# A change to a kernel

A Trainium2 kernel in raw Bass. Each change is traced through the code before it is run; then its result is given, and at the end why.

## The inputs

The reference program's inputs, by name, type and shape:

~~~text
L0_attn_hidden_states: float32 [4, 512, 512]
L0_attn_in_proj_w: float32 [2368, 512]
L0_attn_conv_w: float32 [1280, 1, 4]
L0_attn_conv_b: float32 [1280]
L0_attn_dt_bias: float32 [64]
L0_attn_A_log: float32 [64]
L0_attn_D: float32 [64]
L0_attn_norm_w: float32 [1024]
L0_attn_out_proj_w: float32 [512, 1024]
L0_ffn_SU_ug: float32 [512]
L0_ffn_SU_dp: float32 [2048]
L0_ffn_Wscale_ug: float32 [4096]
L0_ffn_Wscale_dp: float32 [512]
L0_ffn_W_up: float32 [2048, 512]
L0_ffn_W_gate: float32 [2048, 512]
L0_ffn_W_down: float32 [512, 2048]
~~~

## The kernel

This version passes the check below. Parts that the changes do not touch are left out, as marked.

~~~python
from contextlib import ExitStack
import math
import numpy as np
import concourse.bass as bass
from concourse import mybir
F32 = mybir.dt.float32
F32R = mybir.dt.float32r
ALU = mybir.AluOpType
ACT = mybir.ActivationFunctionType
P = 128
BATCH, SEQ, HID = 4, 512, 512
TOK = BATCH * SEQ
NT = TOK // P
KH = HID // P
FF = 2048
CH = 256
NC = FF // CH
FB = FF // P
TPG = 512 // P
INTER, STATE, HEADS, HDIM = 1024, 128, 64, 16
# ... lines 21 to 26 left out
C_H, C_I4, C_I2, C_END = 0, P, 2 * P, 2 * P + HEADS
_c = np.cumsum([0, KH, FB, 1, 1, NB, 40, 10, NB, HID]).tolist()
P_SUG, P_SUD, P_ALOG, P_DTB, P_D, P_CW, P_CB, P_NW, P_WDP, P_END = _c
PASSES = ((0, 0), (0, 1), (1, 0))
def wait(eng, sem, value):
    if isinstance(value, int) and value <= 0:
        return
    eng.wait_ge(sem, value)
def run(steps):
    for _ in steps:
        pass
class Chain:
    def __init__(self, eng, sem, base=0):
        self.eng, self.sem, self.n, self.base = eng, sem, 0, base
    def done(self, ins):
        self.n += 1
        ins.then_inc(self.sem, 1)
    def sync(self):
        wait(self.eng, self.sem, self.base + self.n)
    def step(self, ins):
        self.done(ins)
        self.sync()
def program(nc, x, wug, wsc, wdn, win, wout, cst, par, out):
    ug_s = nc.dram_tensor("ug_split", [NC, P, 2 * KH * 2 * CH], F32, kind="Internal").ap()
# ... lines 51 to 53 left out
    mid_s = nc.dram_tensor("down_half", [FB, P, HID], F32, kind="Internal").ap()
    cum_m = nc.dram_tensor("cum_move", [NB, 2 * HPB, SEQ], F32, kind="Internal").ap()
    cum_s = nc.dram_tensor("cum_stay", [2, SEQ // 64, HEADS, 64], F32, kind="Internal").ap()
    with ExitStack() as ctx:
        res = ctx.enter_context(nc.sbuf_tensor("res", [P, NT, HID], F32))
        cs = ctx.enter_context(nc.sbuf_tensor("cs", [P, C_END], F32))
        pr = ctx.enter_context(nc.sbuf_tensor("pr", [P, P_WDP], F32))
        sug = ctx.enter_context(nc.sbuf_tensor("sug", [P, KH], F32))
        sud = ctx.enter_context(nc.sbuf_tensor("sud", [P, FB], F32))
        acol = ctx.enter_context(nc.sbuf_tensor("acol", [P, 1], F32))
        i2r = ctx.enter_context(nc.sbuf_tensor("i2r", [P, HEADS], F32R))
        ones = ctx.enter_context(nc.sbuf_tensor("ones", [P, P], F32))
        xn = ctx.enter_context(nc.sbuf_tensor("xn", [P, TPG, HID], F32))
        with nc.sbuf_tensor("raw", [P, 2, KH, 2 * CH], F32) as raw:
            pass
        fxT = ctx.enter_context(nc.sbuf_tensor("fxT", [P, 2, KH, SEQ], F32R))
        with nc.sbuf_tensor("draw", [P, 2, 2, HID], F32) as draw:
            pass
        wi = [ctx.enter_context(nc.sbuf_tensor(f"wi{i}", [P, 2, KH, P], F32R)) for i in range(2)]
        with nc.sbuf_tensor("last", [P, 2, HID], F32) as last:
            pass
        with nc.sbuf_tensor("parts", [P, 3, 2, HID], F32R) as parts:
            pass
        wj = [ctx.enter_context(nc.sbuf_tensor(f"wj{i}", [P, 2, KH, P], F32R)) for i in range(3)]
        xT = ctx.enter_context(nc.sbuf_tensor("xT", [P, 2, KH, SEQ], F32R))
        sc = ctx.enter_context(nc.sbuf_tensor("sc", [P, NC, 4], F32))
# ... lines 80 to 83 left out
        banks = [ctx.enter_context(nc.psum_tensor(f"bank{i}", [P, 512], F32)) for i in range(8)]
        s = dict(res=res, cs=cs, pr=pr, sug=sug, sud=sud, acol=acol, i2r=i2r, ones=ones, xn=xn, banks=banks, raw=raw, draw=draw,
                 last=last, parts=parts, fxT=fxT, wi=wi, wj=wj, xT=xT, sc=sc, gate=gate, projected=projected, wi_full=wi_full, wj_full=wj_full)
        begin(nc, s, x, wug, wsc, wdn, win, wout, cst, par, ug_s, dn_s, in_s, out_s, mid_s)
        mixer(nc, s, ug_s, dn_s, wsc, in_s, out_s, cum_m, cum_s, out)
def rsqrt(eng, ch, y, v, t, scale=1.0):
# ... lines 90 to 92 left out
    ch.done(eng.tensor_scalar(v, v, -0.5, None, ALU.mult))
# ... lines 94 to 101 left out
def normalize(dve, st, mv, xn, tiles, ch, free):
    for i, t in enumerate(tiles):
        ch.done(dve.bn_stats(st[:, i, :], t))
    yield
    yield from roots(dve, st, mv, ch)
    yield
    mean, var, d, rstd = (mv[:, i, :] for i in range(4))
    for i, t in enumerate(tiles):
        sem = free(i)
        dve.tensor_scalar(xn[:, i, :], t, mean[:, i:i + 1], rstd[:, i:i + 1], ALU.subtract, ALU.mult).then_inc(sem, 1)
def roots(dve, st, mv, ch):
    ch.sync()
    mean, var, d, rstd = (mv[:, i, :] for i in range(4))
    ch.done(dve.tensor_tensor(mean, st[:, :, 1], st[:, :, 4], ALU.add))
    ch.done(dve.tensor_tensor(var, st[:, :, 2], st[:, :, 5], ALU.add))
    ch.step(dve.tensor_tensor(d, st[:, :, 1], st[:, :, 4], ALU.subtract))
    ch.done(dve.tensor_scalar(mean, mean, 0.5, None, ALU.mult))
    ch.step(dve.scalar_tensor_tensor(d, d, 0.25, d, ALU.mult, ALU.mult))
    ch.step(dve.scalar_tensor_tensor(var, var, 1.0 / HID, d, ALU.mult, ALU.add))
    yield from rsqrt(dve, ch, rstd, var, d)
def begin(nc, s, x, wug, wsc, wdn, win, wout, cst, par, ug_s, dn_s, in_s, out_s, mid_s):
    res, cs, pr, banks, xn, sug, sud, raw, draw, last, parts, fxT, wi, wj, sc = (
        s[n] for n in "res cs pr banks xn sug sud raw draw last parts fxT wi wj sc".split())
    s_g0, s_wi, s_wj, s_in = s["gate"], s["wi_full"], s["wj_full"], s["projected"]
# ... lines 126 to 132 stand in the diff
        for key in (("dn", n // 2, n % 2), ("ug", n // 2 + 1, 2 * (n % 2)), ("ug", n // 2 + 1, 2 * (n % 2) + 1)):
            turns[key] = len(turns)
    for key in [("dn", NC - 1, 0), ("dn", NC - 1, 1)] + [("x", c, t) for c in (2, 3) for t in range(TPG)]:
        turns[key] = len(turns)
    halves, holder, freed = {}, {}, {}
    for n in range(2, UNITS - 1):
        for i, key in enumerate((("dn", n // 2, n % 2), ("ug", n // 2 + 1, 2 * (n % 2)), ("ug", n // 2 + 1, 2 * (n % 2) + 1))
# ... lines 140 to 143 left out
    with ExitStack() as ctx:
        def sb(name, shape, dt=F32):
            return ctx.enter_context(nc.sbuf_tensor(f"b_{name}", shape, dt))
        def sem(name):
            return ctx.enter_context(nc.semaphore(f"b_{name}"))
        xT = [s["xT"], sb("xT1", [P, 2, KH, SEQ], F32R)]
        turned = xT + [fxT, xT[0]]
        wu = [sb(f"wu{i}", [P, 2, KH, 2 * CH], F32R) for i in range(2)]
        wd = [sb(f"wd{i}", [P, 2, 2, HID], F32R) for i in range(2)]
        sil, hf = sb("sil", [P, 2, SEQ]), sb("hf", [P, 2, SEQ])
        hb = sb("hb", [P, 2, 2, 2, SEQ], F32R)
        t1 = sb("t1", [P, KH, 2 * CH])
        mraw = sb("mraw", [P, 2, HID])
        Hr = sb("Hr", [P, P], F32R)
# ... lines 158 to 164 stand in the diff
        s_fr, s_dr, s_mr, s_ms = ([sem(f"{n}{i}") for i in range(2)] for n in ("fr", "dr", "mr", "ms"))
        s_mhi, s_mlo, s_mlv, s_own, s_mv, s_row = (sem(n) for n in "mhi mlo mlv own mv row".split())
        s_ph, s_pl = sem("ph"), sem("pl")
        s_u, s_sil, s_h, s_hi, s_lo, s_d, s_acc = (sem(n) for n in "u sil h hi lo d acc".split())
        U, D, T = banks[0:4], banks[4:8], banks[6:8]
        H, I = cs[:, C_H:C_H + P], cs[:, C_I4:C_I4 + P]
        def ck(c):
            return slice(c * P, (c + 1) * P)
        def group_tile(i):
            if i < 8:
                return res[:, 2 * TPG + i, :]
            if i < 12:
# ... lines 177 to 183 stand in the diff
            return len([n for n in range(i) if by_vector(n)])
        def turn_bank(key):
            i = turns[key]
            return U[i % 4] if i < 8 else U[key[2]] if key[:2] == ("x", 3) else T[i % 2]
        def untransformed(key):
            kind, c, k = key
            return (raw if kind == "ug" else draw)[:, c % 2, k, :]
        def halves_of(n):
            return [key for key, at in halves.items() if at[2] == n]
        def down_bank(n, t):
            return D[t] if n < UNITS - 1 else D[t % 3]
# ... lines 195 to 201 stand in the diff
                return (("dn", c, 0),), (("dn", c, 1),), (("x", 2, 0), ("x", 2, 1)), (("x", 2, 2), ("x", 2, 3))
            if n == UNITS - 1:
                return (), (), (), ()
            return (("dn", c, g),), (("ug", c + 1, 2 * g),), (("ug", c + 1, 2 * g + 1),), ()
        def mixer_block(m):
# ... lines 207 to 214 left out
        def _(sp):
            def fetch(c):
                if c >= 4:
                    sp.wait_ge(s_pl, halves["ug", c - 2, KH - 1][0] + 1)
                elif c >= 2:
                    sp.wait_ge(s_tm, turns["ug", c - 2, KH - 1] + 1)
                sp.dma_start(raw[:, c % 2].rearrange("p k n -> p (k n)"), wug[c]).then_inc(s_fr[c % 2], 16)
# ... lines 222 to 227 left out
            def keep_up(c):
                sp.wait_ge(s_tl, turns["ug", c, KH - 1] + 1)
                sp.dma_start(ug_s[c], wu[c % 2][:].rearrange("p h k n -> p (h k n)").bitcast(F32)).then_inc(s_us, 16)
# ... lines 231 to 241 left out
            def load_ahead():
                sp.wait_ge(s_pl, len(halves))
                sp.wait_ge(s_ms[0], 16 * (BI_DT // 2 + 1))
                for i, block_at in enumerate((BI_DT, BI_B)):
                    sp.dma_start(wi[i][:].rearrange("p h k n -> p (h k n)").bitcast(F32), in_s[block_at]).then_inc(s_wi[i], 16)
                sp.wait_ge(s_tm, turns["dn", NC - 1, 1] + 1)
                sp.wait_ge(s_us, 16)
                src = ug_s[0].rearrange("p (k n) -> p k n", n=2 * CH)
# ... lines 250 to 288 stand in the diff
            fetch_down(2)
            keep_up(1)
            for c in range(1, NC):
                m = 4 * (c - 1)
                load_block(m)
                load_block(m + 1)
                for i in range(2):
                    keep_block(m + i)
# ... lines 297 to 300 left out
                if c + 3 < NC:
                    fetch(c + 3)
# ... lines 303 to 306 left out
                if c + 1 < NC:
                    keep_up(c + 1)
            sp.wait_ge(s_x, 16)
            sp.wait_ge(s_us, 16 * NC)
# ... lines 311 to 314 left out
        def _(pool):
            def butterflies(c, second):
                r = raw[:, c % 2]
                if not second:
# ... lines 319 to 329 left out
                    pool.tensor_tensor(msp[:, m % 2, 1, :], mraw[:, m % 2, :], msp[:, m % 2, 0, :].bitcast(F32),
                                       ALU.subtract).then_inc(s_mlo, 1)
            def low_half(key):
                n, slot, _ = halves[key]
# ... lines 334 to 344 stand in the diff
                if c + 2 < NC:
                    butterflies(c + 2, False)
                for g in range(2):
                    if g and c + 2 < NC:
# ... lines 349 to 355 left out
        def _(pe):
            def group_free(i):
                if by_vector(i):
                    pe.wait_ge(s_gv, scaled_before(i) + 1)
                else:
                    pe.wait_ge(s_gc, copies(i) + 1)
            def group(i):
                pe.wait_ge(s_gl[i], 16)
                if i >= 4:
                    group_free(i - 4)
                pe.matmul(banks[4 + i % 4][:], H16[:], group_tile(i), start=True, stop=True).then_inc(s_g, 1)
            def turn(key, after=0):
                kind, c, k = key
                i = turns[key]
                if 1 < after and key[:2] != ("x", 3):
                    pe.wait_ge(s_acc, TPG * (after - 1))
                if key[:2] == ("x", 3):
                    pe.wait_ge(*((s_sil, 2 * UNITS - 1 + k) if k < 2 else (s_h, 2 * UNITS - 3 + k)))
                elif i >= 10:
                    pe.wait_ge(s_tl, i - 1)
                elif i >= 8:
                    group_free(FB - 10 + i)
                elif i >= 4:
                    pe.wait_ge(s_tl, i - 3)
                to = turn_bank(key)
                if kind == "x":
                    pe.wait_ge(s_row, TPG * c + k + 1)
                    for n in range(KH):
                        ins = pe.transpose(to[:, ck(n)], xn[:, k, ck(n)], I)
                elif key in halves:
                    n, slot, _ = halves[key]
                    pe.wait_ge(s_pl, n + 1)
                    for h in range(2):
                        ins = pe.matmul(to[:], Hr[:], parts[:, slot, h, :], start=(h == 0), stop=(h == 1))
                elif kind == "ug":
                    pe.wait_ge(*((s_fb, 4 * c) if c else (s_b0, 4)))
                    ins = pe.matmul(to[:], H, raw[:, c % 2, k, :], start=True, stop=True)
                else:
                    pe.wait_ge(s_dr[c % 2], 16 * (c // 2 + 1))
                    ins = pe.matmul(to[:], H, draw[:, c % 2, k, :], start=True, stop=True)
                ins.then_inc(s_tm, 1)
            def up(n, j):
                c, g = n // 2, n % 2
                if j == 0:
                    if n < 2:
                        pe.wait_ge(s_tl, turns["x", g, TPG - 1] + 1)
                    pe.wait_ge(s_tl, turns["ug", c, KH - 1] + 1)
                wait(pe, s_sil if j < 2 else s_h, 2 * n - 1 + j % 2)
                for k in range(KH):
                    for i, (a, b) in enumerate(PASSES):
                        ins = pe.matmul(U[j][:], wu[c % 2][:, a, k, ck(j)], xT[g][:, b, k, :],
                                        start=(k == 0 and i == 0), stop=(k == KH - 1 and i == 2))
                ins.then_inc(s_u, 1)
            def turned_until(n):
                return turns["x", 2, TPG - 1] + 1 if n >= UNITS - 2 else max(turns[key] for keys in unit_turns(n + 1) for key in keys) + 1
            def gate_ahead():
# ... lines 412 to 414 left out
                for k in range(KH):
                    for i, (a, b) in enumerate(PASSES):
                        ins = pe.matmul(T[1][:], wj[0][:, a, k, :], fxT[:, b, k, :], start=(k == 0 and i == 0), stop=(k == KH - 1 and i == 2))
                ins.then_inc(s_g0, 1)
            def project_ahead():
                pe.wait_ge(s_tl, turns["x", 3, TPG - 1] + 1)
                pe.wait_ge(s_wi[0], 16)
                for k in range(KH):
                    for i, (a, b) in enumerate(PASSES):
                        ins = pe.matmul(U[0][:], wi[0][:, a, k, :], xT[0][:, b, k, :], start=(k == 0 and i == 0), stop=(k == KH - 1 and i == 2))
                ins.then_inc(s_in, 1)
            def down(n, ts=range(TPG)):
# ... lines 427 to 429 left out
                for t in ts:
# ... lines 431 to 434 left out
                    if t > 1:
                        pe.wait_ge(s_tl, turned_until(n))
                    for j in range(2):
                        for i, (a, b) in enumerate(PASSES):
# ... lines 439 to 456 stand in the diff
                    if n == 0 and j < 2:
                        for i in range(10 + 3 * j, 13 + 3 * j):
                            group(i)
                    for key in keys:
                        turn(key, n)
# ... lines 462 to 466 left out
            for t in range(0, TPG, 2):
                turn(("x", 3, t))
                turn(("x", 3, t + 1))
# ... lines 470 to 472 left out
        def _(act):
            def group(i):
                act.wait_ge(s_g, i + 1)
                act.copy(group_tile(i), banks[4 + i % 4][:]).then_inc(s_gc, 1)
            def turn(key):
                kind, c, k = key
                act.wait_ge(s_tm, turns[key] + 1)
                frm = turn_bank(key)[:]
                if kind == "x":
                    ins = act.copy(turned[c][:, 0, :, ck(k)], frm.rearrange("p (k n) -> p k n", k=KH))
                elif kind == "ug":
                    if k == 0:
                        wait(act, s_us, 16 * (c - 1))
                    ins = act.activation(wu[c % 2][:, 0, k, :], frm, ACT.Copy, scale=sug[:, k:k + 1])
                else:
                    if k == 0:
                        wait(act, s_ds, 16 * (c - 1))
# ... lines 490 to 496 stand in the diff
                    at = TPG * (0, 1, 1, 0)[c] + t
                    act.activation(xn[:, t, :], res[:, TPG * (0, 1, 2, 0)[c] + t, :], ACT.Identity,
                                   bias=mv[:, 1, at:at + 1], scale=mv[:, 3, at:at + 1]).then_inc(s_row, 1)
            def silu(n, j):
                act.wait_ge(s_u, 4 * n + j + 1)
                wait(act, s_h, 2 * n - 1 + j)
                act.activation(sil[:, j, :], U[j][:], ACT.Silu, scale=sc[:, n // 2, j:j + 1]).then_inc(s_sil, 1)
# ... lines 504 to 507 left out
            def high_block(m):
# ... lines 509 to 511 left out
                act.activation(msp[:, m % 2, 0, :], mraw[:, m % 2, :], ACT.Copy,
                               scale=1.0 if dst is in_s else pr[:, P_NW + at:P_NW + at + 1]).then_inc(s_mhi, 1)
            def high_half(key):
                kind, c, k = key
                if halves[key][0] == 0:
                    act.wait_ge(s_gs, 16 * FB)
                if freed[key]:
                    act.wait_ge(s_tm, turns[freed[key]] + 1)
                if kind == "ug":
                    act.wait_ge(s_fb, 4 * c)
# ... lines 522 to 543 stand in the diff
                    m = 4 * (n // 2 - 1) + 2 * (n % 2)
                    high_block(m)
                    high_block(m + 1)
            for n in range(UNITS - 1):
                keys = unit_turns(n)
                silu(n, 0)
                if n == 0:
                    group(11)
                    group(13)
                for key in keys[0]:
                    turn(key)
# ... lines 555 to 560 stand in the diff
                    rows(2)
                for key in keys[2]:
                    turn(key)
                for j in range(2):
                    hidden_high(n, j)
                for key in keys[3]:
                    turn(key)
# ... lines 568 to 573 left out
            rows(3, (0, 1))
            hidden_high(UNITS - 1, 0)
            rows(3, (2, 3))
            hidden_high(UNITS - 1, 1)
            for t in range(TPG):
                turn(("x", 3, t))
        @block.vector
        def _(dve):
            own = Chain(dve, s_own)
            def group(i):
                if by_vector(i):
                    dve.wait_ge(s_g, i + 1)
                    dve.tensor_tensor(group_tile(i), banks[4 + i % 4][:], wdp[:], ALU.mult).then_inc(s_gv, 1)
                else:
                    dve.wait_ge(s_gc, copies(i) + 1)
                    dve.tensor_tensor(group_tile(i), group_tile(i), wdp[:], ALU.mult).then_inc(s_gw, 1)
            def turn(key):
                kind, c, k = key
                dve.wait_ge(s_th, turns[key] + 1)
                frm = turn_bank(key)[:]
                if kind == "x":
                    ins = dve.tensor_tensor(turned[c][:, 1, :, ck(k)], frm.rearrange("p (k n) -> p k n", k=KH),
                                            turned[c][:, 0, :, ck(k)].bitcast(F32), ALU.subtract)
                elif kind == "ug":
                    to = wu[c % 2]
                    ins = dve.scalar_tensor_tensor(to[:, 1, k, :], frm, sug[:, k:k + 1], to[:, 0, k, :].bitcast(F32),
                                                   ALU.mult, ALU.subtract)
                else:
                    to = wd[c % 2]
                    ins = dve.scalar_tensor_tensor(to[:, 1, k, :], frm, sud[:, 2 * c + k:2 * c + k + 1], to[:, 0, k, :].bitcast(F32),
                                                   ALU.mult, ALU.subtract)
                ins.then_inc(s_tl, 1)
            def stats(first, count, tile):
                at = slice(first, first + count)
                return normalize(dve, st[:, at], mv[:, :, at], None, [res[:, tile + t, :] for t in range(count)], own, None)
            def bias(first, count):
                at = slice(first, first + count)
                dve.scalar_tensor_tensor(mv[:, 1, at], mv[:, 0, at], -1.0, mv[:, 3, at], ALU.mult, ALU.mult).then_inc(s_mv, 1)
            def hidden(n, j):
# ... lines 613 to 616 left out
                dve.scalar_tensor_tensor(hf[:, j, :], U[2 + j][:], sc[:, n // 2, 2 + j:3 + j], sil[:, j, :],
# ... lines 618 to 622 left out
            def add(n, ts=range(TPG)):
                for t in ts:
                    dve.wait_ge(s_d, TPG * n + t + 1)
                    r = res[:, TPG * (n % 2) + t, :]
                    dve.tensor_tensor(r, down_bank(n, t)[:], r, ALU.add).then_inc(s_acc, 1)
            def low_block(m):
                if m > NIN:
                    _, _, at = mixer_block(m)
                    nw = P_NW + at
                    dve.wait_ge(s_mhi, m + 1)
# ... lines 633 to 639 stand in the diff
            dve.tensor_copy(s["i2r"][:], cs[:, C_I2:C_I2 + HEADS]).then_inc(s_c, 1)
            dve.tensor_copy(Hr[:], H).then_inc(s_c, 1)
            dve.wait_ge(s_c, 6)
            dve.scalar_tensor_tensor(H16[:].rearrange("p (a i) -> p a i", i=PQ), H.rearrange("p (a i) -> p a i", i=PQ),
                                     cs[:, C_H + PQ - 1:C_H + PQ], eight[:].unsqueeze(1).to_broadcast([P, FB, PQ]),
# ... lines 645 to 668 stand in the diff
                    low_block(m)
                    low_block(m + 1)
            third = stats(TPG, TPG, 2 * TPG)
# ... lines 672 to 693 stand in the diff
                for key in keys[3]:
                    turn(key)
                if n:
                    add(n - 1)
                low_blocks(n)
                if n == UNITS - 4:
                    dve.wait_ge(s_x, 16)
                    next(third)
                if n == UNITS - 3:
                    dve.wait_ge(s_row, 2 * TPG)
                    next(third)
                    next(third)
                    bias(TPG, TPG)
            n = UNITS - 1
            for t in range(TPG):
                add(n - 1, (t,))
                dve.wait_ge(s_acc, TPG * (n - 1) + t + 1)
                own.done(dve.bn_stats(st[:, t, :], res[:, t, :]))
            run(roots(dve, st[:, 0:TPG], mv[:, :, 0:TPG], own))
            bias(0, TPG)
# ... lines 714 to 718 left out
            turn(("x", 3, 0))
            turn(("x", 3, 1))
            add(n, (0, 1))
            turn(("x", 3, 2))
            turn(("x", 3, 3))
            add(n, (2, 3))
def mixer(nc, s, ug_s, dn_s, wsc, in_s, out_s, cum_m, cum_s, out):
    res, cs, pr, banks, ones, acol, i2r, xn, xT, fxT, win, wj, sc = (
        s[n] for n in "res cs pr banks ones acol i2r xn xT fxT wi wj sc".split())
# ... lines 728 to 741 left out
    with ExitStack() as ctx:
        def sb(name, shape, dt=F32):
            return ctx.enter_context(nc.sbuf_tensor(f"m_{name}", shape, dt))
        def sem(name):
            return ctx.enter_context(nc.semaphore(f"ms_{name}"))
        st, mv = sb("st", [P, 2, TPG, 6]), sb("mv", [P, 2, 4, TPG])
# ... lines 748 to 755 left out
        dg, iac = sb("dg", [HEADS, NS - 1, HEADS]), sb("iac", [HEADS, HEADS])
        Bt = sb("Bt", [P, NPC, STATE])
        dd = sb("dd", [P, 2, NPC, HEADS])
        dc = sb("dc", [P, (NS - 1) * HEADS])
# ... lines 760 to 764 left out
        ex, y = sb("ex", [P, SEQ]), sb("y", [P, 2, SEQ])
# ... lines 766 to 770 left out
        (s_xn, s_tr, s_xhi, s_xlo, s_pev, s_rw, s_cv, s_xcv, s_e, s_ln, s_cu, s_ah, s_ce, s_xe, s_w,
         s_nu, s_dw, s_dt, s_as, s_dg, s_G, s_B, s_D, s_gt, s_bt, s_dd, s_X, s_xp, s_A, s_L,
         s_xd, s_mv, s_mp, s_Y, s_S, s_st, s_O, s_E, s_ex, s_y, s_z, s_yf, s_ss, s_yh, s_yl, s_V, s_v,
         s_op, s_oa, s_fin, s_own, s_po, s_z0, s_c0, s_sq, s_kp, s_ix, s_ld, s_wo, s_wd, s_out) = (sem(n) for n in (
             "xn tr xhi xlo pev rw cv xcv e ln cu ah ce xe w nu dw dt as dg G B D gt bt dd X xp A L "
             "xd mv mp Y S st O E ex y z yf ss yh yl V v op oa fin own po z0 c0 sq kp ix ld wo wd out").split())
        s_fxn, s_ftr, s_fxhi, s_fxlo, s_u, s_sil, s_h, s_hi, s_lo, s_d, s_acc = (
            sem(f"f{n}") for n in "xn tr xhi xlo u sil h hi lo d acc".split())
        s_ms, s_fs, s_iw, s_dgx, s_dc = sem("ms"), sem("fs"), sem("iw"), sem("dgx"), sem("dc")
        PB, A, Y, X, S, F = banks[0], banks[1], banks[2], banks[3], banks[4:6], banks[6:8]
        O = S[0]
        I = cs[:, C_I4:C_I4 + P]
        def ck(c):
            return slice(c * P, (c + 1) * P)
        def unit(at, n):
            return cs[0:ROWS, C_I4 + at:C_I4 + at + n]
# ... lines 787 to 808 left out
        def tiles(q):
            q = q if q < BATCH else beside(q)
            return [res[:, TPG * q + i, :] for i in range(TPG)]
# ... lines 812 to 825 left out
        def _(sp):
# ... lines 827 to 848 left out
            def keep(q):
                sp.wait_ge(s_as, q + 1)
                for l in range(2):
                    src = aS[HEADS * l:HEADS * (l + 1), :].bitcast(F32)
# ... lines 853 to 873 left out
            for q in range(ITEMS):
# ... lines 875 to 915 left out
                if q >= 2:
                    g = beside(q)
                    for t in range(TPG):
                        sp.wait_ge(s_acc, TPG * (NC * (q + 1) - 1) + t + 1)
                        sp.dma_start(out[g * SEQ + t * P:g * SEQ + (t + 1) * P], res[:, TPG * g + t, :]).then_inc(s_out, 16)
            sp.wait_ge(s_out, 16 * TPG * BATCH)
        @block.tensor
        def _(pe):
            def in_proj(q, n, half=None):
# ... lines 925 to 946 left out
                else:
                    in_part(to, w, range(KH)).then_inc(s_in, 1)
            def in_part(to, w, ks):
                for k in ks:
                    for i, (a, b) in enumerate(PASSES):
                        ins = pe.matmul(to[:], w[:, a, k, :], xT[:, b, k, :], start=(k == 0 and i == 0), stop=(k == KH - 1 and i == 2))
                return ins
            def turn_tile(q, i):
# ... lines 955 to 959 left out
                for k in range(KH):
                    ins = pe.transpose(PB[:, ck(k)], xn[:, i % 2, ck(k)], I)
                ins.then_inc(s_tr, 1)
            def beside_turn(i, t):
# ... lines 964 to 973 left out
                else:
                    pe.wait_ge(s_ex, NB * mixed)
                for k in range(KH):
                    ins = pe.transpose(beside_bank(i, t)[:, ck(k)], beside_tile(i, t)[:, ck(k)], I)
                ins.then_inc(s_ftr, 1)
            def half_up(n, to, ks=range(KH)):
# ... lines 980 to 988 left out
                for k in ks:
                    for i, (a, b) in enumerate(PASSES):
                        ins = pe.matmul(to[:], w[:, a, k, :], frm[:, b, k, :], start=(k == 0 and i == 0), stop=(k == KH - 1 and i == 2))
# ... lines 992 to 1063 left out
            def x_rows(q, b):
# ... lines 1065 to 1067 left out
                else:
                    pe.wait_ge(s_ex, NB * q + b)
# ... lines 1070 to 1072 left out
            def ydiag(q, b):
# ... lines 1074 to 1076 left out
                pe.wait_ge(s_mv, NB * q + b + 1)
# ... lines 1078 to 1117 left out
            def ends_out(q):
# ... lines 1119 to 1122 left out
                pe.matmul(A[:, 0:(NS - 1) * HEADS], ones[0:HEADS, :], dg[:].rearrange("p k h -> p (k h)"),
                          start=True, stop=True).then_inc(s_dgx, 1)
            def turn_d(q):
                pe.wait_ge(s_w, q + 1)
                wait(pe, s_y, NB * q)
                for i, rows in enumerate((dtf, de)):
                    for k in range(NPC):
                        at = HEADS * (NPC * i + k)
                        ins = pe.transpose(Y[:, at:at + HEADS], rows[0:HEADS, ck(k)], cs[0:HEADS, C_I4:C_I4 + HEADS])
# ... lines 1132 to 1251 left out
        def _(act):
            def raw(q, n, col):
# ... lines 1254 to 1257 left out
                act.activation(cv[:], bank_of(q, at)[:], ACT.Identity, scale=pr[:, w + 3:w + 4],
                               bias=pr[:, P_CB + col:P_CB + col + 1]).then_inc(s_rw, 1)
# ... lines 1260 to 1262 left out
            def b_silu(q):
                wait(act, s_mv, NB * q)
# ... lines 1265 to 1277 left out
            def turn_tile(q, i):
                act.wait_ge(s_tr, TPG * (q - 1) + i + 1)
                act.wait_ge(s_in, NIN * q)
                act.copy(xT[:, 0, :, ck(i)], PB[:].rearrange("p (k n) -> p k n", k=KH)).then_inc(s_xhi, 1)
            def beside_turn(i, t):
                act.wait_ge(s_ftr, before_item(i) + t + 1)
                act.wait_ge(s_u, 2 * NC * min(i, BATCH))
                act.copy(fxT[:, 0, :, ck(t)], beside_bank(i, t)[:].rearrange("p (k n) -> p k n", k=KH)).then_inc(s_fxhi, 1)
            def silu(at, j):
                act.wait_ge(s_g, 2 * at + j + 1)
                wait(act, s_lo, 2 * at - 1 + j)
                act.activation(hf[:, j, :], F[1][:], ACT.Silu, scale=sc[:, at % NC, j:j + 1]).then_inc(s_sil, 1)
# ... lines 1290 to 1300 left out
            def times(q, b):
                act.wait_ge(s_E, NB * q + b + 1)
                wait(act, s_yf, NB * q + b)
                act.activation(ex[:], X[:], ACT.Exp).then_inc(s_ex, 1)
# ... lines 1305 to 1316 left out
            def step_in(q):
# ... lines 1318 to 1321 left out
                act.activation(du[:], PB[:], ACT.Identity, bias=pr[:, P_DTB:P_DTB + 1]).then_inc(s_pev, 1)
# ... lines 1323 to 1331 left out
            def row(q, i):
# ... lines 1333 to 1337 left out
                act.activation(xn[:, i % 2, :], tiles(q)[i], ACT.Identity, bias=mv[:, 0, 1, i:i + 1],
                               scale=mv[:, 0, 3, i:i + 1]).then_inc(s_xn, 1)
            def beside_row(i, t):
# ... lines 1341 to 1347 left out
                act.activation(beside_tile(i, t), tiles(i + BATCH)[t], ACT.Identity, bias=mv[:, 1, 1, t:t + 1],
                               scale=mv[:, 1, 3, t:t + 1]).then_inc(s_fxn, 1)
# ... lines 1350 to 1353 left out
            def to_end(q):
                act.wait_ge(s_ce, q + 1)
                act.activation(de[0:HEADS, :], de[0:HEADS, :], ACT.Exp, scale=acol[0:HEADS, 0:1]).then_inc(s_xe, 1)
# ... lines 1357 to 1360 left out
            def end_decays(q):
                act.wait_ge(s_dgx, q + 1)
                wait(act, s_st, NB * q)
                act.activation(dc[:], A[:, 0:(NS - 1) * HEADS], ACT.Exp).then_inc(s_dc, 1)
# ... lines 1365 to 1462 left out
        def _(dve):
            own = Chain(dve, s_own)
            def stats(q, slot):
                return normalize(dve, st[:, slot], mv[:, slot], None, tiles(q), own, None)
            def bias(slot, done):
                dve.scalar_tensor_tensor(mv[:, slot, 1, :], mv[:, slot, 0, :], -1.0, mv[:, slot, 3, :],
                                         ALU.mult, ALU.mult).then_inc(done, 1)
            def turn_tile(q, i):
                dve.wait_ge(s_xhi, TPG * (q - 1) + i + 1)
                dve.tensor_tensor(xT[:, 1, :, ck(i)], PB[:].rearrange("p (k n) -> p k n", k=KH),
                                  xT[:, 0, :, ck(i)].bitcast(F32), ALU.subtract).then_inc(s_xlo, 1)
            def beside_turn(i, t):
                dve.wait_ge(s_fxhi, before_item(i) + t + 1)
                to = fxT
                dve.tensor_tensor(to[:, 1, :, ck(t)], beside_bank(i, t)[:].rearrange("p (k n) -> p k n", k=KH),
                                  to[:, 0, :, ck(t)].bitcast(F32), ALU.subtract).then_inc(s_fxlo, 1)
            def hidden(at, j):
                dve.wait_ge(s_sil, 2 * at + j + 1)
                dve.wait_ge(s_u, 2 * at + j + 1)
                dve.scalar_tensor_tensor(hf[:, j, :], F[0][:], sc[:, at % NC, 2 + j:3 + j], hf[:, j, :],
# ... lines 1483 to 1486 left out
            def add_down(at, t):
                r = res[:, TPG * beside(at // NC) + t, :]
# ... lines 1489 to 1497 left out
            def conv(q, n, col):
# ... lines 1499 to 1501 left out
                for d in (1, 2, 3):
                    ins = dve.scalar_tensor_tensor(cv[:, d:SEQ], frm[:, 0:SEQ - d], pr[:, w + 3 - d:w + 4 - d],
                                                   cv[:, d:SEQ], ALU.mult, ALU.add)
                    if d < 3:
                        own.step(ins)
# ... lines 1507 to 1524 left out
            def times_g(q, b, j):
# ... lines 1526 to 1528 left out
                if j == 2:
                    ins.then_inc(s_mv, 1)
            def states(q, b):
# ... lines 1532 to 1535 left out
                own.step(dve.tensor_copy(sta[:, 0, :], S[0][:, ck(0)]))
                for k in range(1, NS):
                    at = HEADS * (k - 1) + HPB * b
                    decay = dc[:, at:at + HPB].unsqueeze(2).to_broadcast([P, HPB, HDIM])
                    own.step(dve.tensor_tensor(sta[:, k, :].rearrange("p (h d) -> p h d", h=HPB),
                                               sta[:, k - 1, :].rearrange("p (h d) -> p h d", h=HPB), decay, ALU.mult))
                    ins = dve.tensor_tensor(sta[:, k, :], S[k % 2][:, ck(k // 2)], sta[:, k, :], ALU.add)
                    if k < NS - 1:
                        own.step(ins)
                ins.then_inc(s_st, 1)
            def within(q, b):
# ... lines 1547 to 1552 left out
                dve.scalar_tensor_tensor(y[:, b % 2, :], xc[:, b % 2, :], pr[:, P_D + b:P_D + b + 1], Y[:],
                                         ALU.mult, ALU.add).then_inc(s_y, 1)
            def carried(q, b):
                dve.wait_ge(s_O, NB * q + b + 1)
                dve.wait_ge(s_ex, NB * q + b + 1)
                dve.tensor_tensor(ex[:, QL:SEQ], O[:, QL:SEQ], ex[:, QL:SEQ], ALU.mult).then_inc(s_z, 1)
# ... lines 1559 to 1565 left out
            def step_rest(q):
                dve.wait_ge(s_dw, q + 1)
                own.step(dve.scalar_tensor_tensor(de, dw, -1.0, de, ALU.add, ALU.subtract))
            def step_out(q):
                dve.wait_ge(s_iw, q + 1)
                own.step(dve.tensor_tensor(de, de, dtf, ALU.mult))
                dve.wait_ge(s_ln, q + 1)
                own.step(dve.tensor_tensor(dl, dl, de, ALU.subtract))
                own.step(dve.scalar_tensor_tensor(dl, du[:], 0.0, dl, ALU.max, ALU.add))
# ... lines 1575 to 1580 left out
            def sums_low(q):
                dve.wait_ge(s_ah, q + 1)
                dve.scalar_tensor_tensor(aS[HEADS:P, :], du[HEADS:P, :], acol[HEADS:P, 0:1], aS[HEADS:P, :].bitcast(F32),
                                         ALU.mult, ALU.subtract).then_inc(s_as, 1)
            def ends(q):
                dve.wait_ge(s_xe, q + 1)
                dve.tensor_tensor(de[0:HEADS, :], de[0:HEADS, :], dtf[0:HEADS, :], ALU.mult).then_inc(s_w, 1)
# ... lines 1588 to 1599 left out
            def norm(q):
                dve.wait_ge(s_v, q + 1)
                run(rsqrt(dve, own, rr[:, TPG:2 * TPG], rr[:, 0:TPG], rr[:, 2 * TPG:3 * TPG], 1.0 / INTER))
# ... lines 1603 to 1617 left out
            dve.tensor_scalar(iac[:], cs[0:HEADS, C_I2:C_I2 + HEADS], acol[0:HEADS, 0:1], None, ALU.mult).then_inc(s_z0, 1)
# ... lines 1619 to 1632 left out
            for q in range(BATCH):
                more = q < BATCH - 1
                other = stats(beside(q + 1), 1) if more else None
                following = stats(q + 1, 0)
                for b in range(NB):
# ... lines 1638 to 1664 left out
                    if b == 4 and more:
                        next(other)
                    if b == 6:
                        next(following)
# ... lines 1669 to 1688 left out
                    if b in (3, 4) and more:
                        next(other)
                    if b == 4 and more:
                        bias(1, s_fs)
                    if b in (5, 6):
                        next(following)
# ... lines 1695 to 1756 left out
        def _(pool):
# ... lines 1758 to 1767 left out
            own = Chain(pool, s_po)
# ... lines 1769 to 1776 left out
            def copies(q, b):
                wait(pool, s_E, NB * q + b - 1)
                pool.tensor_copy(i2x[:, b % 2, :].rearrange("p (h d) -> p h d", d=HDIM),
                                 i2r[:, HPB * b:HPB * (b + 1)].bitcast(F32).unsqueeze(2).to_broadcast([P, HPB, HDIM])).then_inc(s_ix, 1)
# ... lines 1781 to 1795 left out
            def end_rows(q):
# ... lines 1797 to 1799 left out
                pool.tensor_tensor(dg[:], cu[:, 1:NS, QL - 1:QL].to_broadcast([HEADS, NS - 1, HEADS]),
                                   iac[:].unsqueeze(1).to_broadcast([HEADS, NS - 1, HEADS]), ALU.mult).then_inc(s_dg, 1)
                pool.tensor_tensor(de[0:HEADS].rearrange("p (k l) -> p k l", k=NK),
                                   cu[:, :, QL - 1:QL].to_broadcast([HEADS, NK, QL]), cu, ALU.subtract).then_inc(s_ce, 1)
# ... lines 1804 to 1818 left out
def kernel(**inputs):
    import concourse.bacc as _bacc
    from concourse.bass_utils import run_bass_kernel_spmd as _run
    I = {k.split("_", 1)[1]: np.asarray(v) for k, v in inputs.items()}
# ... lines 1823 to 1825 left out
    def rows(wT):
        K, N = wT.shape
        return wT.reshape(K // P, P, N).transpose(1, 0, 2).reshape(P, -1)
    gate, up = I["ffn_W_gate"], I["ffn_W_up"]
    wug = np.stack([rows(np.concatenate([w[c * CH:(c + 1) * CH] for w in (gate, up)]).T) for c in range(NC)])
    sc = I["ffn_Wscale_ug"]
    wsc = np.stack([np.concatenate([cols(sc[o + c * CH:o + (c + 1) * CH]) for o in (FF, 0)], 1) for c in range(NC)])
# ... lines 1833 to 1841 left out
    cst = np.concatenate([had, np.tile(eye, (1, 4)), np.tile(np.eye(HEADS, dtype=f), (2, 1))], 1)
    par = np.concatenate([
# ... lines 1844 to 1856 left out
~~~

## The check

Each version is built for the chip and then run in the instruction-level simulator with its race detector on. The run must end, and the outputs must be finite and agree with the reference within bounds. A version can fail by a data race, a semaphore race, a deadlock, NaN or inf, wrong values, a read of memory that it has not written, or a refusal by the build. The simulator fills memory that was never written with NaN and refuses most reads of bytes that still belong to an earlier tile.

## Change 1, to the kernel above

~~~diff
--- before.py
+++ after.py
@@ -126,7 +126,7 @@
     UNITS = 2 * NC
     PQ = P // FB
     turns = {}
-    for key in ([("ug", 0, k) for k in range(KH)] + [("x", 0, t) for t in range(TPG)] + [("x", 1, t) for t in range(TPG)]
+    for key in ([("x", 0, t) for t in range(TPG)] + [("ug", 0, k) for k in range(KH)] + [("x", 1, t) for t in range(TPG)]
                 + [("ug", 1, 0), ("dn", 0, 0), ("ug", 1, 1), ("dn", 0, 1), ("ug", 1, 2), ("ug", 1, 3)]):
         turns[key] = len(turns)
     for n in range(2, UNITS - 2):
@@ -158,7 +158,7 @@
         msp = sb("msp", [P, 2, 2, HID], F32R)
         wdp, eight, H16 = sb("wdp", [P, HID]), sb("eight", [P, PQ]), sb("H16", [P, P])
         st, mv = sb("st", [P, 2 * TPG, 6]), sb("mv", [P, 4, 2 * TPG])
-        s_par, s_c, s_ex, s_x0, s_x1, s_x, s_sc = (sem(n) for n in "par c ex x0 x1 x sc".split())
+        s_par, s_wdp, s_c, s_ex, s_x0, s_x1, s_x, s_sc = (sem(n) for n in "par wdp c ex x0 x1 x sc".split())
         s_g, s_gv, s_gc, s_gp, s_gw, s_gs = (sem(n) for n in "g gv gc gp gw gs".split())
         s_gl = [sem(f"gl{i}") for i in range(FB)]
         s_tm, s_th, s_tl, s_b0, s_fb, s_us, s_ds = (sem(n) for n in "tm th tl b0 fb us ds".split())
@@ -177,7 +177,7 @@
                 return draw[:, (i - 8) // 2, i % 2, :]
             return (mraw if i < 14 else last)[:, i % 2, :]
         def by_vector(i):
-            return i >= 8 and i % 2 == 0
+            return i >= FB // 2 and i % 2 == 0
         def copies(i):
             return len([n for n in range(i) if not by_vector(n)])
         def scaled_before(i):
@@ -195,7 +195,7 @@
         def unit_turns(n):
             c, g = n // 2, n % 2
             if n == 0:
-                return (), (("x", 1, 0), ("x", 1, 1)), (("x", 1, 2), ("x", 1, 3)), ()
+                return (), (), tuple(("x", 1, t) for t in range(TPG)), ()
             if n == 1:
                 return (), (("ug", 1, 0), ("dn", 0, 0)), (("ug", 1, 1), ("dn", 0, 1)), (("ug", 1, 2), ("ug", 1, 3))
             if n == UNITS - 2:
@@ -250,39 +250,32 @@
                 for i, kind in enumerate((0, 2, 1)):
                     sp.dma_start(wj[i][:].rearrange("p h k m -> p (h k) m").bitcast(F32), src[:, :, ck(kind)]).then_inc(s_wj[i], 16)
             xt = x.rearrange("(t p) n -> p t n", p=P)
-            sp.dma_start(cs[:, 0:C_I2], cst[:, 0:C_I2]).then_inc(s_par, 16)
-            sp.dma_start(cs[:, C_I2:C_END], cst[:, 5 * P:5 * P + HEADS]).then_inc(s_par, 16)
-            sp.dma_start(pr[:], par[:, 0:P_WDP]).then_inc(s_par, 16)
-            sp.dma_start(wdp[:], par[:, P_WDP:P_END]).then_inc(s_par, 16)
             def load_group(i):
                 sp.dma_start(group_tile(i), wdn[PQ * i:PQ * (i + 1)].rearrange("i (a n) -> a i n", a=FB)).then_inc(s_gl[i], 16)
-            fetch(0)
+            sp.dma_start(res[:, 0:TPG, :], xt[:, 0:TPG, :]).then_inc(s_x0, 16)
             for i in range(4):
                 load_group(i)
-            sp.dma_start(res[:, 0:TPG, :], xt[:, 0:TPG, :]).then_inc(s_x0, 16)
+            fetch(0)
+            for i in range(4, 8):
+                load_group(i)
             sp.dma_start(res[:, TPG:2 * TPG, :], xt[:, TPG:2 * TPG, :]).then_inc(s_x1, 16)
-            sp.wait_ge(s_x0, 16)
-            for i in range(4, 12):
+            for i in range(8, FB):
                 load_group(i)
             fetch(1)
-            for i in range(12, FB):
-                load_group(i)
-            sp.dma_start(sc[:], wsc.rearrange("c p n -> p c n")).then_inc(s_sc, 16)
             for i in range(FB):
-                if i < 4:
+                if i == FB - 1:
+                    fetch(2)
+                if i < FB // 2:
                     sp.wait_ge(s_gp, i + 1)
                 elif by_vector(i):
                     sp.wait_ge(s_gv, scaled_before(i) + 1)
                 else:
-                    sp.wait_ge(s_gw, copies(i) - 3)
+                    sp.wait_ge(s_gw, copies(i) - FB // 2 + 1)
                 sp.dma_start(mid_s[:, PQ * i:PQ * (i + 1), :], group_tile(i)).then_inc(s_gs, 16)
-                if i == 4:
-                    fetch(2)
-                if i == 8:
-                    keep_up(0)
             sp.wait_ge(s_gs, 16 * FB)
             fetch_down(0)
             fetch_down(1)
+            keep_up(0)
             sp.dma_start(res[:, 2 * TPG:NT, :], xt[:, 2 * TPG:NT, :]).then_inc(s_x, 16)
             fetch(3)
             keep_down(0)
@@ -334,11 +327,11 @@
                 pool.wait_ge(s_ph, n + 1)
                 pool.tensor_tensor(parts[:, slot, 1, :], untransformed(key), parts[:, slot, 0, :].bitcast(F32),
                                    ALU.subtract).then_inc(s_pl, 1)
-            pool.wait_ge(s_par, 64)
-            for i in range(4):
+            pool.wait_ge(s_wdp, 16)
+            for i in range(FB // 2):
                 pool.wait_ge(s_gc, i + 1)
                 pool.tensor_tensor(group_tile(i), group_tile(i), wdp[:], ALU.mult).then_inc(s_gp, 1)
-            pool.wait_ge(s_gw, FB // 2)
+            pool.wait_ge(s_gw, FB // 4)
             butterflies(1, False)
             butterflies(1, True)
             for c in range(NC):
@@ -439,18 +432,18 @@
                             ins = pe.matmul(down_bank(n, t)[:], hb[:, n % 2, a, j, ck(t)], wd[c % 2][:, b, j, :],
                                             start=(j == 0 and i == 0), stop=(j == 1 and i == 2))
                     ins.then_inc(s_d, 1)
-            pe.wait_ge(s_par, 64)
+            pe.wait_ge(s_par, 48)
             pe.wait_ge(s_c, 8)
             for i in range(4):
                 group(i)
+            for t in range(TPG):
+                turn(("x", 0, t))
+            group(4)
+            group(5)
             for k in range(KH):
                 turn(("ug", 0, k))
-            for i in range(4, 8):
+            for i in range(6, 10):
                 group(i)
-            for t in range(TPG):
-                turn(("x", 0, t))
-            group(8)
-            group(9)
             for n in range(UNITS):
                 for j, keys in enumerate(unit_turns(n)):
                     up(n, j)
@@ -490,7 +483,7 @@
                     ins = act.activation(wd[c % 2][:, 0, k, :], frm, ACT.Copy, scale=sud[:, 2 * c + k:2 * c + k + 1])
                 ins.then_inc(s_th, 1)
             def rows(c, ts=range(TPG)):
-                act.wait_ge(s_mv, max(1, c))
+                act.wait_ge(s_mv, c + 1)
                 if c:
                     act.wait_ge(s_tm, turns["x", c - 1, TPG - 1] + 1)
                 for t in ts:
@@ -522,22 +515,26 @@
                 else:
                     act.wait_ge(s_dr[c % 2], 16 * (c // 2 + 1))
                 act.copy(parts[:, halves[key][1], 0, :], untransformed(key)).then_inc(s_ph, 1)
-            act.wait_ge(s_par, 64)
+            act.dma_start(cs[:, 0:C_I2], cst[:, 0:C_I2]).then_inc(s_par, 16)
+            act.dma_start(pr[:], par[:, 0:P_WDP]).then_inc(s_par, 16)
+            act.dma_start(cs[:, C_I2:C_END], cst[:, 5 * P:5 * P + HEADS]).then_inc(s_par, 16)
+            act.dma_start(wdp[:], par[:, P_WDP:P_END]).then_inc(s_wdp, 16)
+            act.dma_start(sc[:], wsc.rearrange("c p n -> p c n")).then_inc(s_sc, 16)
+            act.wait_ge(s_par, 48)
             act.activation(s["acol"][:], pr[:, P_ALOG:P_ALOG + 1], ACT.Exp).then_inc(s_ex, 1)
             act.wait_ge(s_c, 8)
             for i in range(4):
                 group(i)
-            for k in range(KH):
-                turn(("ug", 0, k))
-            group(4)
-            group(5)
             rows(0)
             for t in range(TPG):
                 turn(("x", 0, t))
+            group(4)
+            group(5)
+            for k in range(KH):
+                turn(("ug", 0, k))
             group(6)
             group(7)
             group(9)
-            rows(1)
             act.wait_ge(s_sc, 16)
             def high_blocks(n):
                 if n >= 2:
@@ -555,6 +552,7 @@
                 silu(n, 1)
                 if n == 0:
                     group(15)
+                    rows(1)
                 for key in keys[1]:
                     turn(key)
                 if n == UNITS - 2:
@@ -633,7 +631,7 @@
                     dve.scalar_tensor_tensor(msp[:, m % 2, 1, :], mraw[:, m % 2, :], pr[:, nw:nw + 1],
                                              msp[:, m % 2, 0, :].bitcast(F32), ALU.mult, ALU.subtract).then_inc(s_mlv, 1)
             dve.memset(s["ones"][:], 1.0).then_inc(s_c, 1)
-            dve.wait_ge(s_par, 64)
+            dve.wait_ge(s_par, 48)
             dve.tensor_reduce(eight[:], I.rearrange("p (a i) -> p i a", i=PQ), mybir.AxisListType.X, ALU.add).then_inc(s_c, 1)
             dve.tensor_scalar(sug[:], pr[:, P_SUG:P_SUG + KH], 1.0 / math.sqrt(HID), None, ALU.mult).then_inc(s_c, 1)
             dve.tensor_scalar(sud[:], pr[:, P_SUD:P_SUD + FB], 0.5 / math.sqrt(FF), None, ALU.mult).then_inc(s_c, 1)
@@ -645,24 +643,32 @@
                                      ALU.mult, ALU.mult).then_inc(s_c, 1)
             dve.wait_ge(s_ex, 1)
             dve.tensor_scalar(s["acol"][:], s["acol"][:], -1.0, None, ALU.mult).then_inc(s_c, 1)
+            dve.wait_ge(s_x0, 16)
+            for t in range(TPG):
+                own.done(dve.bn_stats(st[:, t, :], res[:, t, :]))
+            run(roots(dve, st[:, 0:TPG], mv[:, :, 0:TPG], own))
+            bias(0, TPG)
             dve.wait_ge(s_fr[0], 16)
             for n, op in enumerate((ALU.add, ALU.subtract)):
                 dve.tensor_tensor(t1[:, n::2, :], raw[:, 0, 0::2, :], raw[:, 0, 1::2, :], op).then_inc(s_b0, 1)
             dve.wait_ge(s_b0, 2)
             for n, op in enumerate((ALU.add, ALU.subtract)):
                 dve.tensor_tensor(raw[:, 0, 2 * n:2 * n + 2, :], t1[:, 0:2, :], t1[:, 2:4, :], op).then_inc(s_b0, 1)
-            for landed, c in ((s_x0, 0), (s_x1, 1)):
-                dve.wait_ge(landed, 16)
-                for t in range(TPG * c, TPG * c + TPG):
-                    own.done(dve.bn_stats(st[:, t, :], res[:, t, :]))
-            run(roots(dve, st, mv, own))
-            bias(0, 2 * TPG)
+            for t in range(TPG):
+                turn(("x", 0, t))
             for k in range(KH):
                 turn(("ug", 0, k))
-            for t in range(TPG):
-                turn(("x", 0, t))
-            for i in (8, 4, 5, 6, 7, 9):
-                group(i)
+            dve.wait_ge(s_wdp, 16)
+            group(8)
+            group(9)
+            second = stats(TPG, TPG, TPG)
+            dve.wait_ge(s_x1, 16)
+            next(second)
+            next(second)
+            group(10)
+            group(11)
+            next(second)
+            bias(TPG, TPG)
             def low_blocks(n):
                 if n >= 2:
                     m = 4 * (n // 2 - 1) + 2 * (n % 2)
@@ -672,22 +678,15 @@
             for n in range(UNITS - 1):
                 keys = unit_turns(n)
                 if n == 0:
-                    for i in range(10, 14):
+                    for i in range(12, FB):
                         group(i)
                 for key in keys[0]:
                     turn(key)
-                if n == 0:
-                    group(14)
-                    group(15)
                 for key in keys[1]:
                     turn(key)
-                if n == 0:
-                    for key in keys[2]:
-                        turn(key)
                 hidden(n, 0)
-                if n:
-                    for key in keys[2]:
-                        turn(key)
+                for key in keys[2]:
+                    turn(key)
                 hidden(n, 1)
                 hidden_low(n, 0)
                 hidden_low(n, 1)
~~~

### Trace

1. Hunks in order.
 - `turns`: x0 takes 0..3, ug0 takes 4..7, x1 keeps 8..11, and later indices are unchanged.
 - New semaphore `s_wdp`. `by_vector` is rewritten with FB//2.
 - `unit_turns(0)`: all four x1 turns go to j=2.
 - SP: parameter loads leave, the load order changes, `wait_ge(s_x0, 16)` goes, `fetch(2)` moves to i=15, and `keep_up(0)` moves after the `s_gs` wait.
 - Pool: scales groups 0..7, then waits `s_gw` 4.
 - PE: `s_par` 48, with x0 turned before ug0.
 - ACT: issues five DMAs, `rows` waits c+1, turns are reordered, and `rows(1)` moves inside unit 0.
 - DVE: statistics are split in two halves, and groups and turns are reordered.

2. Constants. FB = 2048/128 = 16, so `i >= FB // 2` is still `i >= 8`. Vector groups are 8, 10, 12, 14; ACT copies 0..7, 9, 11, 13, 15 (12 copies).
 `s_par` now gets three DMAs, and ACT, PE and DVE all wait 48, the full sum, so no partial completion can satisfy it.
 Is `wdp` read before it lands? Its readers are Pool's group multiply, after `pool.wait_ge(s_wdp, 16)`, and DVE `group`, first called after `dve.wait_ge(s_wdp, 16)`. `sc` is covered by ACT's `act.wait_ge(s_sc, 16)`; the first DVE use in `hidden` follows a silu, and its own wait lines are left out. ACT may issue these plain copies: the Trainium skill's DMA page allows HWDGE from ACT.

3. Start-up cycle? ACT waits `s_par`, performs the Exp (`s_ex`), then waits `s_c` 8. DVE needs only `s_par` and `s_ex` to reach 8. PE waits both. No cycle.

4. PSUM for the first turns. x0 uses i=0..3, `U[i % 4]`, which is untouched before. Each waits `s_row` k+1 from `rows(0)`, which waits `s_mv` 1. DVE gives that after `s_x0`, four `bn_stats`, `roots` and `bias(0, TPG)`.
 ug0 has i=4..7 in the same banks and waits `s_tl` i-3: i=4 needs 1, i=7 needs 4. DVE increments `s_tl` for x0 first and waits `s_th` before each, so both readers of the bank have finished. PE also waits `s_b0` 4. DVE completes the four butterfly operations before `turn(("x", 0, 0))`, needing only `s_fr[0]` and its own `s_b0` 2.
 ACT and DVE use the same turn order, x0 then ug0, so `s_th` and `s_tl` counts name the right turns.
 `up(0, 0)` waits `s_tl` 4 and then 8, so every U bank is read out.

5. Groups through banks 4..7.
 PE order is 0..3, x0, 4, 5, ug0, 6..9. Group 4 needs `s_gc` 1, group 5 needs 2, and group 9 needs `group_free(5)`, `s_gc` 6. ACT copies 0..3, then turns x0, then copies 4 and 5, turns ug0, and copies 6, 7, 9. PE issues x0 before 4, matching ACT.
 In unit 0, groups 10, 11, 12 follow `up(0, 0)`. Group 12 waits `s_gv` 1, DVE `group(8)`, already called before the second statistics. Group 13 waits `s_gc` 9 (ACT group 9). Group 14 waits `s_gv` 2, DVE `group(10)`. Group 15 waits `s_gc` copies(11)+1 = 10, ACT group 11.

6. Does DVE block inside the second statistics? `group(10)` needs `s_g` 11, which PE gives after `up(0, 0)`; its `s_tl` 8 has been supplied. `group(11)` needs `s_gc` 10, ACT group 11 after `silu(0, 0)`, which needs `s_u` 1 and `s_sc`. Neither waits on `s_mv` 2. ACT group 13 needs `s_g` 14, from PE after `up(0, 1)`, whose wait value 2*0-1+1 = 0 is skipped. Then `bias(TPG, TPG)` gives `s_mv` 2.
 `rows(1)` waits `s_mv` 2 after `silu(0, 1)` and group 15. PE group 15 does not need rows. DVE groups 12..15 need `s_g` 13, `s_gc` 11, `s_g` 15, `s_gc` 12, all given before ACT's `rows(1)`. No loop.

7. x1 turns at j=2. i=8 writes T[0], bank 6, after `group_free(14)`, `s_gv` 4. i=9 writes bank 7 after `group_free(15)`, `s_gc` 12. i=10 waits `s_tl` 9 and i=11 waits 10.
 DVE now does `hidden(0, 0)` before these turns. It needs `up(0, 2)`, which PE issues before `turn(("x", 1, 0))` with skipped wait -1. `hidden(0, 1)` needs `up(0, 3)`, after i=11, and DVE has turned x1 by then. ACT turns x1 before `hidden_high`, so it does not wait for `s_h` too soon. `up(1, 0)` waits `s_tl` 12. This closes.

8. `s_mv` sequence: 1, 2, third 3, final 4; `rows(c)` waits c+1 for c=0..3. Is mv overwritten early? The third pass writes only `st` first, then waits `s_row` 8 before `roots`. `rows(1)` waits `s_tm` 4, so xn has been read by PE's x0 transposes.
 The generator count: `second` takes three `next` calls then `bias`, the same stop sequence the third pass and the mixer use. The body of `rsqrt` is left out. The halves of `st` and `mv` are disjoint, and `own` counts only own instructions, so intervening groups do not disturb `sync`.

9. Pool and SP. Pool loop: i=0 waits `s_gc` 1, i=7 waits 8, and ACT's first eight copies are 0..7. `s_gw` is now incremented by 9, 11, 13, 15, total 4 = FB//4.
 SP: i=7 waits `s_gp` 8; i=8 waits `s_gv` 1; i=9 waits `s_gw` 8-7 = 1; i=15 waits 11-7 = 4.
 Could Pool's `butterflies(1)` overwrite `t1` while DVE reads it? `s_gw` 4 comes after DVE's turn of ug0, which follows `s_th`, `s_tm` and PE's `s_b0` 4, so those reads are complete.

10. Moved transfers. With `wait_ge(s_x0, 16)` gone, groups 4..15 load into res tiles 2*TPG.., `draw`, `mraw` and `last`; none has an earlier user. Each has its own `s_gl[i]`. `last` shares bytes with `parts`, whose first write waits `s_gs` 256.
 `fetch(2)` overwrites raw[:, 0] after `s_tm` turns["ug",0,3]+1 = 8, so all ug0 matmuls are complete and DVE passed `s_fr[0]` 16 long before. SP reaches it at i=15 with no dependency on it by earlier groups.
 The load of res[:, 2*TPG:NT] follows `s_gs` 256, so the group stores have read those tiles.

11. `keep_up(0)` now sits after `fetch_down(1)`. Could two stores on `s_us` mix counts? ACT's ug2 turn waits 16 while `keep_up(1)` may be in flight. The Trainium skill's DMA page warns of this for a shared semaphore. The printed code had no `s_us` wait between the two stores before the change either, and the move only brings them closer. `keep_up(1)` waits `s_tl` 18, whose dn0 turns need `fetch_down(0)`; several SP waits stand between. A slight doubt remains, not a new dependency.
 Is progress blocked by the later position? `keep_up(0)` needs `s_tl` 8, already met; ug2 is turned well after.

12. DVE overwrites res by `add` only after `s_d`, which descends from the x turns and hence from `rows` of the same half. Late `rows(1)` is covered, since `down(1)` requires `up(1)` and so `s_tl` 12.

13. Weighing: all printed counts agree and no cycle appears. The riskiest new access is ug0 reusing banks 0..3 after x0, closed by `pe.wait_ge(s_tl, i - 3)`. The remaining doubt is the `s_us` sharing and the unseen lines. The forecast is a pass.

Verdict before the run: it passes the check (chance of passing: 87 in 100).

### Result

The version failed with a semaphore race.

~~~text
SemaphoreRace: Activation (I-2338) waits for semaphore $142 b_us >= 16, which can be met by SP (I-110) (incremented it to 16) and also by SP (I-119) (incremented it to 32): on hardware the wait may pass after either.
~~~

## Trying a fix

Step 11 names the pair. Activation's ug2 wait `b_us >= 16` can be met by SP I-110, `keep_up(0)`, or I-119, `keep_up(1)`. The move behind the `s_gs` wait set it off. `keep_up(c)` must wait for the earlier stores' 16 * c; doing it there covers every pair of stores too.

~~~diff
--- before.py
+++ after.py
@@ -227,4 +227,5 @@
                 sp.dma_start(draw[:, c % 2], mid_s[2 * c:2 * c + 2].rearrange("a p n -> p a n")).then_inc(s_dr[c % 2], 16)
             def keep_up(c):
+                wait(sp, s_us, 16 * c)
                 sp.wait_ge(s_tl, turns["ug", c, KH - 1] + 1)
                 sp.dma_start(ug_s[c], wu[c % 2][:].rearrange("p h k n -> p (h k n)").bitcast(F32)).then_inc(s_us, 16)
~~~

At each `keep_up(c)` exactly c stores have been issued on `s_us`, so SP's wait for 16 * c counts all of them and the next increments come after it. The wait is skipped at c = 0. Each counted store is already issued and waits for nothing further, so no deadlock should arise. The remaining risk is a second ordering that rested on the old place of `keep_up(0)`, in lines left out, or a fault hidden so far. Chance of passing: 86 in 100.

The patched version passed the check.

The pass confirms that ordering the stores on `s_us` removes the race; a chip run was not made. The wait at c = 1 cures it. "`keep_up(c)` must wait" is too wide: the unchanged kernel passed without this wait at later c. From c = 2 the patch adds waits that no run showed to be needed.

## Why change 1 failed

An increment that a wait did not count is safe if it is ordered after the wait or after the increments counted. Before the change, `keep_up(0)` was followed by group stores 9 to 15, which `s_gs` 256 covers. The move puts it behind that wait, so those stores no longer prove its completion before `keep_up(1)` is issued. The bodies of `keep_down` and `fetch_down` are partly left out, but the message shows that nothing in them orders the two stores' increments. The Trainium skill's DMA page makes each engine's semaphore write land after that engine's earlier writes; that the checker credits this is inferred.

A chip is exposed too: eight engines finished with both stores also sum to 16, and ACT could then rewrite `wu[0]` while the other eight still read it. That needs a large skew between engines; not run.

The trace in hindsight. Step 11 reached the right pair, wait value and skill page warning, then dismissed them: "The printed code had no `s_us` wait between the two stores before the change either, and the move only brings them closer". It assumed that only an explicit `s_us` wait could separate the stores. Listing the DMAs issued after `keep_up(0)` and waited for before `keep_up(1)`, before and after the change, would have shown the lost cover.

"Several SP waits stand between" names none that implies the first store's completion. The printed wait of `fetch(3)`, `s_tm` 18, needs only turns fed by loads issued before `keep_up(0)`. Step 13 then counted this as a remaining doubt under a pass. The bank counts of steps 4 and 7 hold on recount, but they say nothing of when a store completes.

To carry over. When a DMA is moved past a wait on a different semaphore, check whether later DMAs covered by that wait were what proved it complete, and whether the next DMA on its own semaphore can now be in flight with it.
